# A change to a kernel

A Trainium2 kernel in raw Bass. Each change is traced through the code before it is run; then its result is given, and at the end why.

## The inputs

From the reference program:

~~~python
kernel_name = 'mk_decoder_postln_d1_seqx_r8_675d49'
~~~

The reference program's inputs, by name, type and shape:

~~~text
x: float32 [4, 256, 256]
itok_BxS_13_99985: int32 [4, 256]
ctx_2048: float32 [4, 256, 256]
L0_attn_q_proj: float32 [256, 256]
L0_attn_k_proj: float32 [256, 256]
L0_attn_v_proj: float32 [256, 256]
L0_attn_o_proj: float32 [256, 256]
L0_ffn_Wr: float32 [256, 4]
L0_ffn_br: float32 [4]
L0_ffn_Wg: float32 [4, 256, 1024]
L0_ffn_Wu: float32 [4, 256, 1024]
L0_ffn_Wd: float32 [4, 1024, 256]
~~~

## The kernel

This version passes the check below. Parts that the changes do not touch are left out, as marked.

~~~python
from contextlib import ExitStack
import numpy as np
import concourse.bass as bass
import concourse.mybir as mybir
F32, F16, BF16, I32, U8 = (mybir.dt.float32, mybir.dt.float16, mybir.dt.bfloat16, mybir.dt.int32,
                          mybir.dt.uint8)
ALU, ACT, AX = mybir.AluOpType, mybir.ActivationFunctionType, mybir.AxisListType
P = 128
B, S, D = 4, 256, 256
H, DK = 16, 16
E, F = 4, 1024
T = B * S
NT = T // P
# ... lines 14 to 16 left out
NS = NT + E - 1
NA = NT - TB
NSA = NA + E - 1
DENSE_AT = (3, 6)
assert NSA + TB == NS and len(DENSE_AT) == TB
# ... lines 22 to 27 left out
SLOT = 64
# ... lines 29 to 35 left out
W_SCALE = 256.0
# ... lines 37 to 52 left out
WARM_START, WARM_GAP = 30, 8
DOWN = 2 * NK * F
def build(nc, x_tok, xT, ids, wqkvT, woT, ctxT, Wr, br, Wf, out):
    ctx = ExitStack()
    with ctx:
# ... lines 58 to 68 left out
        X1 = sb("X1", [P, NT, ROW], F32)
# ... lines 70 to 72 left out
        before = sb("before", [P, P], F16)
# ... lines 74 to 84 left out
        ids_sb = sb("ids_sb", [P, NT], I32)
        ge = sb("ge", [P, E + 1, NT], F32)
# ... lines 87 to 89 left out
        over = sb("over", [P, E, NT], F32)
# ... lines 91 to 98 left out
        tile_i = sb("tile_i", [P, 2, NS], I32)
# ... lines 100 to 114 left out
        pick = sb("pick", [P, E, TB], F32)
# ... lines 116 to 118 left out
        at = [0]
# ... lines 120 to 140 left out
        QT = [QT0, QT1, wf_hi[:, tail:tail + H * S].rearrange("p (h t) -> p h t", h=H)]
        KT = [KT0, KT1, wf_hi[:, tail + H * S:].rearrange("p (h t) -> p h t", h=PAIRS)]
        Vs = carve([NT, VROW], F32)
# ... lines 144 to 154 left out
        at[0] = 0
# ... lines 156 to 168 left out
        at[0] = early_end
# ... lines 170 to 174 left out
        at[0] = batch_end
        late = [carve([CH], F32) for _ in range(LATE)]
        assert at[0] <= on_end
        first_hi.append(carve([NF, P], F16))
        first_lo.append(carve([NF, P], F16))
        first_hi.append(h_hi)
        first_lo.append(h_lo)
# ... lines 182 to 186 left out
        sorted2 = nc.dram_tensor("sorted2", [NSA * P, ROW], F32, kind="Internal").ap()
# ... lines 188 to 193 left out
        const_z, const_r, const_s, const_m, const_q2, row_z, fillrow = (sem(n) for n in (
            "const_z", "const_r", "const_s", "const_m", "const_q2", "row_z", "fillrow"))
# ... lines 196 to 205 left out
        link_v, link_g = sem("link_v"), sem("link_g")
        oh_rdy, cnt_rdy, cnt_sb, pos_rdy, tile_rdy = (sem(n) for n in ("oh_rdy", "cnt_rdy", "cnt_sb", "pos_rdy", "tile_rdy"))
        scat2, scat3 = sem("scat2"), sem("scat3")
        scat_out = [sem(f"scat_out{i}") for i in range(2)]
        ld2 = [sem(f"ld2_{i}") for i in range(NSA)]
# ... lines 211 to 215 left out
        oT_last, oT_hi_last, oT_lo_last, id_rdy, pick_rdy, scat3_sent = (sem(n) for n in (
            "oT_last", "oT_hi_last", "oT_lo_last", "id_rdy", "pick_rdy", "scat3_sent"))
# ... lines 218 to 236 left out
        def stacked_at(step):
            return 2 * TB + step // 2 if step % 2 == 0 and 2 * TB + step // 2 < NT else None
        def projected_at(step):
            return 2 * TB + (step + 1) // 2 if step % 2 == 1 and 2 * TB + (step + 1) // 2 < NT else None
# ... lines 241 to 284 left out
        def _(sp):
# ... lines 286 to 296 left out
            for scratch, rows in ((sorted2, NSA * P), (sorted3, NR3)):
                sp.dma_start(scratch.rearrange("(n p) d -> p n d", p=P),
                             fill[:, :].unsqueeze(1).to_broadcast([P, rows // P, ROW])).then_inc(filled, 16)
            def load(n):
# ... lines 301 to 305 left out
                elif n >= NCH - LATE:
                    sp.wait_ge(res1, NT)
# ... lines 308 to 314 left out
            def max_rows(b):
                sp.wait_ge(mT_done, b + 1)
                if b == 0:
                    sp.wait_ge(const_z, 1)
                    sp.wait_ge(const_q2, 2)
                row = 3 * DK
                rows = QT[b % 3][row:row + 1, :, :].rearrange("o h (t k r) -> o k (h t) r", t=TB, r=32)
# ... lines 322 to 334 left out
            sp.wait_ge(scat2, 16 * NA)
# ... lines 336 to 343 left out
            for i in range(NS):
                row = sp.value_load(row_i[0:1, i:i + 1], min_val=0, max_val=NR3 - P)
# ... lines 346 to 349 left out
        def _(pool):
            g = nc.gpsimd
            links = [0]
            def link(ins):
                links[0] += 1
                ins.then_inc(link_g, 1)
                pool.wait_ge(link_g, links[0])
            g.iota(tiles[:, :], pattern=[[1, NS]], base=0, channel_multiplier=0,
                   allow_small_or_imprecise_dtypes=True)
            g.iota(steps[:, :], pattern=[[P, NS]], base=0, channel_multiplier=0,
                   allow_small_or_imprecise_dtypes=True)
            g.iota(region[:, :], pattern=[[T, E]], base=0, channel_multiplier=0,
                   allow_small_or_imprecise_dtypes=True)
            g.memset(cnt[:, :, :], 0.0)
            g.memset(reset[:, :, :], 1.0)
            g.memset(reset_e[:, :, :], 1.0)
            g.memset(ones[:, :].bitcast(F32), float(np.array([0x3C003C00], np.uint32).view(np.float32)[0]))
            g.memset(identH[:, :].bitcast(F32), 0.0)
            link(g.memset(before[:, :].bitcast(F32), 0.0))
            g.memset(reset[:, :, 0:1], 0.0)
            g.memset(reset_e[:, :, 0:1], 0.0)
            g.affine_select(out=before[:, :], in_=before[:, :], compare_op=ALU.is_ge, fill=1.0,
                            base=0, pattern=[[-1, P]], channel_multiplier=1).then_inc(const_r, 1)
            for j in range(2):
                g.memset(Qs[j][:, :, 3, :], 0.0)
                g.memset(Ks[j][:, :, 3, :], 0.0)
            link(g.affine_select(out=identH[:, :], in_=identH[:, :], compare_op=ALU.not_equal, fill=1.0,
                                 base=0, pattern=[[-1, P]], channel_multiplier=1))
            for j in range(2):
                last = g.memset(Ks[j][:, :, 3, 0:1], 1.0)
            last.then_inc(const_s, 1)
            g.memset(identB[:, :].bitcast(F32), 0.0)
            g.memset(Vs[:, :, 0:H * VW].rearrange("p t (h c) -> p t h c", c=VW)[:, :, :, DK], 1.0)
            g.memset(Vs[:, :, H * VW:VROW], 0.0)
            link(g.memset(maskS[:, :, :].bitcast(F32), 0.0))
            g.affine_select(out=identB[:, :], in_=identB[:, :], compare_op=ALU.not_equal, fill=1.0,
                            base=0, pattern=[[-1, P]], channel_multiplier=1)
            g.affine_select(out=maskS[:, :, :], in_=maskS[:, :, :], compare_op=ALU.is_ge, fill=NEG,
                            base=0, pattern=[[0, G], [-1, P]], channel_multiplier=1).then_inc(const_m, 1)
            g.memset(identF[:, :], 0.0)
            link(g.memset(maskT[:, :, :].bitcast(F32), 0.0))
            g.affine_select(out=identF[:, :], in_=identF[:, :], compare_op=ALU.not_equal, fill=1.0,
                            base=0, pattern=[[-1, P]], channel_multiplier=1)
# ... lines 393 to 398 stand in the diff
            g.memset(QT[1][0:SLOT, 1::2, :].bitcast(F32), 0.0).then_inc(const_q2, 1)
            pool.wait_ge(const_q2, 2)
            link(g.memset(fill[:, :], 0.0))
            g.memset(fill[:, D:D + 1], PAD_TOKEN).then_inc(fillrow, 1)
            g.memset(minus_half[:, :], -0.5)
            g.memset(X1[:, :, D + 1:D + 2], 0.0)
            link(g.iota(X1[:, :, D], pattern=[[P, NT]], base=0, channel_multiplier=1,
                        allow_small_or_imprecise_dtypes=True))
            def inv_std(var, n, out_sem):
                link(g.tensor_scalar(veps[:, 0:n], var, EPS, None, ALU.add))
                g.tensor_tensor(rstd[:, 0:n], veps[:, 0:n], minus_half[:, 0:n], ALU.pow).then_inc(out_sem, 1)
            def scatter2(b):
                for j in range(TB):
                    tt = TB * b + j
                    pool.wait_ge(x1_rdy, tt + 1)
                    g.indirect_dma_start(sorted2[:, :], bass.IndirectOffsetOnAxis(ap=pos_i[:, tt:tt + 1], axis=0),
                                         X1[:, tt, :], None, bounds_check=NSA * P - 1,
                                         oob_is_err=False).then_inc(scat2, 16)
            pool.wait_ge(st_rdy, 2 * NG)
            g.memset(QT[0][DK * 2:SLOT, 1::2, :].bitcast(F32), 0.0).then_inc(row_z, 1)
            pool.wait_ge(filled, 32)
            pool.wait_ge(pos_rdy, 1)
            for b in range(B - 1):
                pool.wait_ge(mv1, TB * (b + 1))
                inv_std(mv[:, :, 1], TB, rs1)
                if b == 1:
                    for j, at_ in enumerate(DENSE_AT):
                        g.tensor_copy(XS[:, at_, D:D + 2], X1[:, NA + j, D:D + 2]).then_inc(id_rdy, 1)
                scatter2(b)
            for j in range(TB):
                tt = NA + j
                pool.wait_ge(mv1, tt + 1)
                link(g.tensor_scalar(veps[:, j:j + 1], mv[:, j, 1:2], EPS, None, ALU.add))
                g.tensor_tensor(rstd[:, j:j + 1], veps[:, j:j + 1], minus_half[:, 0:1], ALU.pow).then_inc(rs1, 1)
            def inv_std2(i):
                pool.wait_ge(mv2, i + 1)
                link(g.tensor_scalar(veps[:, i % 2:i % 2 + 1], mv[:, i % 2, 1:2], EPS, None, ALU.add))
                g.tensor_tensor(rstd[:, i % 2:i % 2 + 1], veps[:, i % 2:i % 2 + 1], minus_half[:, 0:1],
                                ALU.pow).then_inc(rs2, 1)
# ... lines 438 to 467 left out
        def _(act):
            a = nc.scalar
            def split_hi(n):
                src, arrived, value = staged(n)
                act.wait_ge(arrived, value)
                if ORDER[n] < NCTX:
                    act.wait_ge(proj_v, NT)
                a.activation(chunk_dst(ORDER[n], True), src, ACT.Copy, scale=W_SCALE).then_inc(c_hi, 1)
# ... lines 476 to 479 left out
            def proj_hi(tt):
# ... lines 481 to 489 left out
                a.activation(Ks[j][:, :, 0:3:2, :], qk[:, 1].unsqueeze(2).to_broadcast(rep), ACT.Copy,
                             scale=1 / W_SCALE).then_inc(qkv_hi, 1)
                a.activation(Qs[j][:, :, 0:2, :], qk[:, 0].unsqueeze(2).to_broadcast(rep), ACT.Copy,
                             scale=1 / W_SCALE).then_inc(qkv_hi, 1)
                if tt < NT - 1:
                    value_copy(tt)
            def value_copy(tt):
                act.wait_ge(proj_v, tt + 1)
                a.activation(v_heads(tt)[:, :, 0:DK],
                             ps[:, bank_v(tt), 0:D].rearrange("p (h c) -> p h c", h=H), ACT.Copy,
                             scale=1 / W_SCALE).then_inc(qkv_hi, 1)
            def q_odds(tt):
                b, j = divmod(tt, TB)
                act.wait_ge(qT_rdy, tt + 1)
                a.activation(QT[b % 3][SLOT:P, 1::2, j * P:(j + 1) * P],
                             ps16(bank_qT(tt), slice(SLOT, P)).rearrange("p (h t) -> p h t", h=PAIRS),
                             ACT.Copy).then_inc(q_odd, 1)
            x_split(0)
            for k in range(NK):
                act.wait_ge(in_wqkv[k], 16)
                a.activation(wqkv_hi[:, k], wqkv_st[:, k], ACT.Copy, scale=W_SCALE).then_inc(w_hi, 1)
# ... lines 511 to 542 left out
            a.activation(wo_hi, wo_st, ACT.Copy, scale=W_SCALE).then_inc(w_hi, 1)
            n = 0
            for step in range(STEPS):
# ... lines 546 to 555 left out
                if b == 1 and g == 2:
                    value_copy(NT - 1)
# ... lines 558 to 582 left out
            for s in range(NS + LOGIT_LAG):
# ... lines 584 to 593 left out
                if k is not None:
# ... lines 595 to 597 left out
                    a.activation(sg_s, ps[:, 1, 0:D], ACT.Silu, scale=1 / W_SCALE).then_inc(sg2, 1)
                if j is not None:
                    split_hi(n)
                    n += 1
                    for half in range(2):
# ... lines 603 to 605 left out
                        a.activation(sg[:, half * 512:(half + 1) * 512], ps[:, (1, 7)[half], :], ACT.Silu,
                                     scale=1 / W_SCALE).then_inc(bsg, 1)
# ... lines 608 to 647 left out
            def silu(i, half):
# ... lines 649 to 651 left out
                a.activation(sg[:, half * 512:(half + 1) * 512], ps[:, 2 * half, :], ACT.Silu,
                             scale=1 / W_SCALE).then_inc(sg3, 1)
# ... lines 654 to 680 left out
        def _(dve):
            v = nc.vector
            links = [0]
            def link(ins):
                links[0] += 1
                ins.then_inc(link_v, 1)
                dve.wait_ge(link_v, links[0])
            def split_lo(n):
                dve.wait_ge(c_hi, n + 1)
                v.scalar_tensor_tensor(out=chunk_dst(ORDER[n], False), in0=staged(n)[0], scalar=W_SCALE,
                                       in1=chunk_dst(ORDER[n], True), op0=ALU.mult,
                                       op1=ALU.subtract).then_inc(c_lo, 1)
            def slot_tiles(which, n):
                link(v.tensor_tensor(over[:, :, :], run[:, :, n - 1:n].to_broadcast([P, E, NT]),
                                     steps[:, 0:NT].unsqueeze(1).to_broadcast([P, E, NT]), ALU.is_gt))
                link(v.reduce_sum(nt_e[:, :], over[:, :, :], AX.X))
                link(v.tensor_tensor_scan(end_e[:, :], reset[:, 0, 1:1 + E], nt_e[:, :], 0.0, ALU.mult, ALU.add))
                link(v.tensor_tensor(tile_ge[:, :, :], tiles[:, :].unsqueeze(2).to_broadcast([P, NS, E - 1]),
                                     end_e[:, 0:E - 1].unsqueeze(1).to_broadcast([P, NS, E - 1]), ALU.is_ge))
                link(v.reduce_sum(tile_e[:, :], tile_ge[:, :, :], AX.X))
                v.tensor_copy(tile_i[:, which, :], tile_e[:, :]).then_inc(tile_rdy, 1)
            def running():
                link(v.tensor_tensor_scan(run[:, :, :].rearrange("p e i -> p (e i)"),
                                          reset[:, :, :].rearrange("p e i -> p (e i)"),
                                          cnt[:, :, :].rearrange("p e i -> p (e i)"), 0.0, ALU.mult, ALU.add))
            def counts():
                dve.wait_ge(cnt_rdy, 1)
                v.tensor_copy(cum[:, 0:NA, :], ps[:, 7, 0:NA * E].rearrange("p (i e) -> p i e", e=E))
                v.tensor_copy(cnt[:, :, 0:NA], ps[:, 7, 256:256 + NA * E].rearrange("p (i e) -> p e i", e=E)
                              ).then_inc(cnt_sb, 1)
            def slots():
                link(v.tensor_tensor(base_e[:, :], end_e[:, :], nt_e[:, :], ALU.subtract))
                link(v.tensor_tensor(run[:, :, 0:NA], run[:, :, 0:NA], cnt[:, :, 0:NA], ALU.subtract))
                link(v.scalar_tensor_tensor(out=run[:, :, 0:NA], in0=base_e[:, :].unsqueeze(2).to_broadcast([P, E, NA]),
                                            scalar=float(P), in1=run[:, :, 0:NA], op0=ALU.mult, op1=ALU.add))
                link(v.tensor_tensor(where[:, 0:NA, :], cum[:, 0:NA, :],
                                     run[:, :, 0:NA].rearrange("p e i -> p i e"), ALU.add))
                link(v.tensor_tensor(where[:, 0:NA, :], where[:, 0:NA, :], oh[:, 0:NA, :], ALU.mult))
                link(v.reduce_sum(pos[:, 0:NA], where[:, 0:NA, :], AX.X))
                v.tensor_copy(pos_i[:, 0:NA], pos[:, 0:NA]).then_inc(pos_rdy, 1)
            def logits(part):
# ... lines 722 to 730 left out
                v.tensor_tensor(lg[:, r, :], lg[:, r, :], top[:, r].unsqueeze(2).to_broadcast([P, n, E]),
                                ALU.subtract).then_inc(lg_sb, 1)
            def top_expert(part):
# ... lines 734 to 737 left out
                link(v.tensor_tensor_scan(where[:, r, :].rearrange("p i e -> p (i e)"),
                                          reset_e[:, r, :].rearrange("p i e -> p (i e)"),
                                          ohf[:, r, :].rearrange("p i e -> p (i e)"), 0.0, ALU.mult, ALU.add))
                link(v.scalar_tensor_tensor(out=ohf[:, r, :], in0=where[:, r, :], scalar=1.0, in1=ohf[:, r, :],
                                            op0=ALU.is_equal, op1=ALU.mult))
                v.tensor_tensor(oh[:, r, :], ohf[:, r, :], valid[:, r].unsqueeze(2).to_broadcast([P, n, E]),
                                ALU.mult).then_inc(oh_rdy, 1)
            def top_weight(part):
                r = slice(*PARTS[part])
                dve.wait_ge(ex_rdy, part + 1)
                v.tensor_scalar(off[:, r], valid[:, r], -NOWHERE, NOWHERE, ALU.mult, ALU.add)
                link(v.reduce_sum(top[:, r], ex[:, r, :], AX.X))
                link(v.reciprocal(top[:, r], top[:, r]))
                v.tensor_scalar(XS[:, r, D + 1], top[:, r], 1 / W_SCALE, None, ALU.mult).then_inc(w_rdy, 1)
            def places(part):
                first, last = PARTS[part]
                r, n = slice(first, last), last - first
                dve.wait_ge(cnt_rdy, part + 2)
                dve.wait_ge(scat2, 16 * NA)
                v.tensor_copy(cnt[:, :, r], ps[:, PART_BANK[part], 256:256 + n * E].rearrange("p (i e) -> p e i", e=E))
                link(v.tensor_tensor(cum[:, r, :], ps[:, PART_BANK[part], 0:n * E].rearrange("p (i e) -> p i e", e=E),
                                     region[:, :].unsqueeze(1).to_broadcast([P, n, E]), ALU.add))
                running()
                link(v.tensor_tensor(cum[:, r, :], cum[:, r, :], cnt[:, :, r].rearrange("p e i -> p i e"),
                                     ALU.subtract))
                link(v.tensor_tensor(where[:, r, :], cum[:, r, :],
                                     run[:, :, r].rearrange("p e i -> p i e"), ALU.add))
                link(v.tensor_tensor(where[:, r, :], where[:, r, :], oh[:, r, :], ALU.mult))
                link(v.reduce_sum(pos[:, r], where[:, r, :], AX.X))
                v.tensor_tensor(pos_i[:, r], pos[:, r], off[:, r], ALU.add).then_inc(pos_rdy, 1)
            def tile_rows():
                link(v.tensor_scalar(jump[:, :], nt_e[:, :], float(-P), float(T), ALU.mult, ALU.add))
                link(v.tensor_tensor(tile_ge[:, :, :], tile_ge[:, :, :],
                                     jump[:, 0:E - 1].unsqueeze(1).to_broadcast([P, NS, E - 1]), ALU.mult))
                link(v.reduce_sum(tile_row[:, :], tile_ge[:, :, :], AX.X))
                v.tensor_tensor(row_i[:, :], tile_row[:, :], steps[:, :], ALU.add).then_inc(row_rdy, 1)
            dve.wait_ge(in_ids, 16)
            v.memset(ge[:, 0, :], 1.0)
            v.memset(ge[:, E, :], 0.0)
            for e in range(1, E):
                ins = v.tensor_scalar(ge[:, e, :], ids_sb[:, :], float(e * VOCAB_PART), None, ALU.is_ge)
# ... lines 779 to 786 stand in the diff
                v.tensor_tensor(xTv_lo[:, :, t], xT_st[:, :, t], xTv_hi[:, :, t], ALU.subtract).then_inc(x_lo, 1)
            x_low(0)
            for k in range(NK):
# ... lines 790 to 803 stand in the diff
                for lo, src, hi in ((
                        (Ks[j][:, :, 1, :], qk[:, 1], Ks[j][:, :, 0, :]),
                        (Qs[j][:, :, 2, :], qk[:, 0], Qs[j][:, :, 0, :]))):
                    dve.wait_ge(qkv_hi, 3 * tt + 2)
                    v.scalar_tensor_tensor(out=lo, in0=src, scalar=1 / W_SCALE, in1=hi,
                                           op0=ALU.mult, op1=ALU.subtract).then_inc(qkv_lo, 1)
            def stacks(tt):
                b, j = divmod(tt, TB)
                dve.wait_ge(kT_rdy, tt + 1)
                v.tensor_copy(KT[b % 3][:, :, j * P:(j + 1) * P],
                              ps16(bank_kT(tt)).rearrange("p (h t) -> p h t", h=PAIRS)).then_inc(kT_done, 1)
                dve.wait_ge(qT_rdy, tt + 1)
                v.tensor_copy(QT[b % 3][0:SLOT, 0::2, j * P:(j + 1) * P],
                              ps16(bank_qT(tt), slice(0, SLOT)).rearrange("p (h t) -> p h t", h=PAIRS)
                              ).then_inc(q_even, 1)
            def maxima(b, g, between=None):
                n = NG * b + g
                dst = Mn[b % 2].rearrange("p (h t) -> p t h", t=TB)[:, :, G * g:G * (g + 1)]
                if g == 0 and b >= 2:
                    dve.wait_ge(mT_done, b - 1)
                dve.wait_ge(s_rdy, 2 * n + 1)
                v.tensor_reduce(dst[:, 0], ps[:, 0, :].rearrange("p (a k) -> p a k", a=G),
                                AX.X, ALU.max, negate=True).then_inc(maxed, 1)
                if between is not None:
                    between()
                dve.wait_ge(s_rdy, 2 * n + 2)
                v.tensor_reduce(dst[:, 1],
                                ps[:, 1:3, :].rearrange("p c (a k) -> p a c k", a=G),
                                AX.XY, ALU.max, negate=True).then_inc(maxed, 1)
            def max_T(b):
                dve.wait_ge(maxed, 2 * NG * (b + 1))
                if b >= 2:
                    dve.wait_ge(m_row, 64 * (b - 1))
                v.transpose(mT[b % 2], Mn[b % 2]).then_inc(mT_done, 1)
            def outputs(b, qt):
                o = ps[:, back_bank(b, qt), :].rearrange("p (h c) -> p h c", c=HEAD)
                dve.wait_ge(oS_rdy, TB * b + qt + 1)
                link(v.reciprocal(Or[:, qt, :], o[:, :, DK]))
                if qt == 0 and b >= 1:
                    dve.wait_ge(oT_rdy, b)
                v.tensor_tensor(On[:, qt, :].rearrange("p (h c) -> p h c", c=DK), o[:, :, 0:DK],
                                Or[:, qt, :].unsqueeze(2).to_broadcast([P, H, DK]), ALU.mult).then_inc(o_norm, 1)
            def o_lo(b):
                dve.wait_ge(oT_hi, b + 1)
                if b >= 1:
                    dve.wait_ge(wo_rdy, TB * b)
                v.tensor_tensor(OT_lo, ps[:, out_bank(b), :].rearrange("p (j k t) -> p j k t", j=TB, k=NK), OT_hi,
                                ALU.subtract).then_inc(oT_lo, 1)
            def residual(b):
                for j in range(TB):
                    tt = TB * b + j
                    dve.wait_ge(wo_rdy, TB * (b + 1))
                    dve.wait_ge(in_xtok, 16)
                    v.scalar_tensor_tensor(out=X1[:, tt, 0:D], in0=ps[:, project_bank(b), j * D:(j + 1) * D],
                                           scalar=1 / W_SCALE, in1=X1[:, tt, 0:D], op0=ALU.mult, op1=ALU.add).then_inc(res1, 1)
            def stats1(b):
                for j in range(TB):
                    tt = TB * b + j
                    dve.wait_ge(res1, tt + 1)
                    v.bn_stats(st[:, j, :], X1[:, tt, 0:D]).then_inc(bn1, 1)
                for j in range(TB):
                    tt = TB * b + j
                    dve.wait_ge(bn1, tt + 1)
                    if b >= 1 and j == 0:
                        dve.wait_ge(rs1, b)
                    v.bn_aggr(mv[:, j, :], st[:, j, :]).then_inc(mv1, 1)
            def norm1(b):
                dve.wait_ge(rs1, b + 1)
                for j in range(TB):
                    tt = TB * b + j
                    dve.wait_ge(mv1, tt + 1)
                    v.tensor_scalar(X1[:, tt, 0:D], X1[:, tt, 0:D], mv[:, j, 0:1], rstd[:, j:j + 1],
                                    ALU.subtract, ALU.mult).then_inc(x1_rdy, 1)
            proj_lo(0)
            proj_lo(1)
            stacks(0)
            stacks(1)
            maxima(0, 0)
            proj_lo(2)
            maxima(0, 1)
            maxima(0, 2)
            maxima(0, 3)
            max_T(0)
            x_low(2)
            proj_lo(3)
# ... lines 889 to 894 stand in the diff
            v.scalar_tensor_tensor(out=wo_lo, in0=wo_st, scalar=W_SCALE, in1=wo_hi,
                                   op0=ALU.mult, op1=ALU.subtract).then_inc(w_lo, 1)
            n = 0
            for step in range(STEPS):
                b, g = divmod(step, NG)
                if step + AHEAD < STEPS and step != EARLY + 1:
                    if 1 <= b < B - 1 and g == 1:
                        maxima(*divmod(step + AHEAD, NG), between=lambda: outputs(b - 1, 0))
                    else:
                        maxima(*divmod(step + AHEAD, NG))
                if 1 <= b < B - 1 and g == 1:
                    outputs(b - 1, 1)
                elif b == B - 1 and g == 1:
                    outputs(b - 1, 0)
                    outputs(b - 1, 1)
                    norm1(b - 2)
                    o_lo(b - 1)
                if step == EARLY:
                    maxima(B - 1, NG - 1)
                    max_T(B - 1)
                if g == 2 and b + 1 < B - 1:
                    max_T(b + 1)
                if b >= 1:
                    if g == project_at(b):
                        residual(b - 1)
                        stats1(b - 1)
                    elif g == 1 and b == B - 2:
                        norm1(b - 2)
                    elif b == B - 1 and g == 3:
                        norm1(b - 1)
                if stacked_at(step) is not None:
                    stacks(stacked_at(step))
                for _ in range(min(1, ATT_LO[step])):
                    split_lo(n)
                    n += 1
                if b == B - 2 and g == 2:
                    o_lo(b - 1)
                for _ in range(ATT_LO[step] - 1):
                    split_lo(n)
# ... lines 934 to 940 left out
            for j in range(TB):
# ... lines 942 to 944 left out
                v.tensor_tensor(OT_lo[:, j], ps[:, LAST_T[j], 0:D].rearrange("p (k t) -> p k t", k=NK), OT_hi[:, j],
                                ALU.subtract).then_inc(oT_lo_last, 1)
            def last_residual(j):
                tt = NT - TB + j
                dve.wait_ge(wo_rdy, tt + 1)
                v.scalar_tensor_tensor(out=X1[:, tt, 0:D], in0=ps[:, LAST_O[j], 0:D], scalar=1 / W_SCALE,
                                       in1=X1[:, tt, 0:D], op0=ALU.mult, op1=ALU.add).then_inc(res1, 1)
                dve.wait_ge(res1, tt + 1)
                v.bn_stats(st[:, j, :], X1[:, tt, 0:D]).then_inc(bn1, 1)
            def last_mean(j):
                tt = NT - TB + j
                dve.wait_ge(bn1, tt + 1)
                v.bn_aggr(mv[:, j, :], st[:, j, :]).then_inc(mv1, 1)
            def last_norm(j):
                dve.wait_ge(rs1, B + j)
                v.tensor_scalar(XS[:, DENSE_AT[j], 0:D], X1[:, NA + j, 0:D], mv[:, j, 0:1], rstd[:, j:j + 1],
                                ALU.subtract, ALU.mult).then_inc(x1_rdy, 1)
# ... lines 962 to 964 left out
            def dense_low(j, half):
                dve.wait_ge(bhhi, 2 * j + half + 1)
                v.tensor_tensor(h_lo[:, 4 * half:4 * half + 4], ps[:, (2, 7)[half], :].rearrange("p (k t) -> p k t", t=P),
                                h_hi[:, 4 * half:4 * half + 4], ALU.subtract).then_inc(bhlo, 1)
            inv = 1 / W_SCALE
            for s in range(NS + LOGIT_LAG):
# ... lines 971 to 977 left out
                if s < NS:
                    dve.wait_ge(a2hi, s + 1)
                    v.tensor_tensor(a_lo[s % 2], ps[:, 0, 0:D].rearrange("p (k t) -> p k t", k=NK),
                                    a_hi[s % 2], ALU.subtract).then_inc(a2lo, 1)
# ... lines 982 to 985 left out
                if k is not None:
# ... lines 987 to 989 left out
                    v.scalar_tensor_tensor(out=hh_s, in0=ps[:, 1, 0:D], scalar=inv, in1=sg_s,
                                           op0=ALU.mult, op1=ALU.mult).then_inc(h2, 1)
                if j is not None:
                    split_lo(n)
                    n += 1
                    dve.wait_ge(pick_rdy, 1)
                    for half in range(2):
# ... lines 997 to 999 left out
                        for e in (2 * half, 2 * half + 1):
                            last = v.scalar_tensor_tensor(
                                out=dense_h(j, e), in0=ps[:, (1, 7)[half], (e % 2) * D:(e % 2 + 1) * D],
                                scalar=pick[:, e, j:j + 1], in1=sg[:, e * D:(e + 1) * D], op0=ALU.mult, op1=ALU.mult)
# ... lines 1004 to 1006 left out
                if k is not None:
                    dve.wait_ge(h2hi, k + 1)
                    v.tensor_tensor(hs_lo, ps[:, 2, 0:D].rearrange("p (k t) -> p k t", k=NK),
                                    hs_hi, ALU.subtract).then_inc(h2lo, 1)
# ... lines 1011 to 1017 left out
                if 0 <= j < NS:
# ... lines 1019 to 1021 left out
                    v.scalar_tensor_tensor(out=res[j % 2], in0=ps[:, (3, 4)[j % 2], 0:D], scalar=inv,
                                           in1=XS[:, j, 0:D], op0=ALU.mult, op1=ALU.add).then_inc(r2, 1)
                i = s - 4
                if 0 <= i < NS:
                    dve.wait_ge(rs2, i + 1)
                    v.tensor_scalar(XS[:, i, 0:D], res[i % 2], mv[:, i % 2, 0:1], rstd[:, i % 2:i % 2 + 1],
                                    ALU.subtract, ALU.mult).then_inc(x2_rdy, 1)
# ... lines 1029 to 1038 left out
            slot_tiles(1, NS)
# ... lines 1040 to 1044 left out
            def x_lo3(i):
                dve.wait_ge(a3hi, i + 1)
                v.tensor_tensor(a_lo[i % 2], ps[:, 6, 0:D].rearrange("p (k t) -> p k t", k=NK),
                                a_hi[i % 2], ALU.subtract).then_inc(a3lo, 1)
            def gated(i, half):
# ... lines 1050 to 1054 left out
                v.scalar_tensor_tensor(out=hh[:, half * 512:(half + 1) * 512], in0=ps[:, 2 * half + 1, :], scalar=inv,
                                       in1=sg[:, half * 512:(half + 1) * 512],
                                       op0=ALU.mult, op1=ALU.mult).then_inc(h3, 1)
            def h_lo3(i, half):
                dve.wait_ge(h3hi, 2 * i + half + 1)
                hi, lo = h_of(i)
                v.tensor_tensor(lo[:, 4 * half:4 * half + 4],
                                hh[:, half * 512:(half + 1) * 512].rearrange("p (k t) -> p k t", t=P),
                                hi[:, 4 * half:4 * half + 4], ALU.subtract).then_inc(h3lo, 1)
            def statistics(i):
# ... lines 1065 to 1068 left out
                v.scalar_tensor_tensor(out=res[p], in0=ps[:, 7, 0:D], scalar=XS[:, i, D + 1:D + 2],
                                       in1=XS[:, i, 0:D], op0=ALU.mult, op1=ALU.add).then_inc(r3, 1)
# ... lines 1071 to 1075 left out
            def finish(i):
# ... lines 1077 to 1079 left out
                v.tensor_scalar(fin[p], res[p], mv[:, p, 0:1], rstd[:, p:p + 1],
                                ALU.subtract, ALU.mult).then_inc(f3, 1)
# ... lines 1082 to 1112 left out
        def _(pe):
            t = nc.tensor
            def count(bank, first, last):
                n = (last - first) * E
                onehot = oh[:, first:last, :].rearrange("p i e -> p (i e)")
                t.matmul(ps[:, bank, 0:n], before[:, :], onehot, start=True, stop=True)
# ... lines 1119 to 1124 left out
            def keep_warm(n, moving, bank=6):
                for _ in range(n):
                    t.matmul(ps[:, bank, 0:moving.shape[-1]], ones[:, :], moving, start=True, stop=True)
            pe.wait_ge(const_r, 1)
            pe.wait_ge(oh_rdy, 1)
            count(7, 0, NA)
            def qkv(tt):
# ... lines 1132 to 1136 left out
                if tt < NT - 1:
                    value_product(tt)
            def value_product(tt):
# ... lines 1140 to 1142 left out
                if tt == NT - 1:
# ... lines 1144 to 1161 left out
            def scores(b, g):
                n = NG * b + g
                q, k = QT[b % 3], KT[b % 3]
# ... lines 1165 to 1194 left out
            def scores_T(b, g):
                n = NG * b + g
                q, k = QT[b % 3], KT[b % 3]
# ... lines 1198 to 1218 left out
                if n >= 1:
                    pe.wait_ge(o_sb, n)
                for kt in range(TB):
                    for i in range(G):
                        at_ = (G * g + i) * VW
                        q = Pf[n % 2][:, 0:2, i * P:(i + 1) * P] if kt == 0 else Pf[n % 2][:, 2, i * P:(i + 1) * P]
                        last = t.matmul(ps[i * HEAD:(i + 1) * HEAD, 6, kt * P:S], Vs[:, TB * b + kt, at_:at_ + HEAD], q,
                                        start=kt == 0, stop=kt == TB - 1, tile_position=(0, i * HEAD))
                last.then_inc(av_rdy, 1)
            def out_S(b, qt):
                pe.wait_ge(o_sb, NG * (b + 1))
                if back_bank(b, qt) == 7:
                    if qt == 1:
                        pe.wait_ge(o_norm, TB * b + 1)
                    elif b == 0:
                        pe.wait_ge(q_even, NT - 1)
                        pe.wait_ge(q_odd, NT - 1)
                    else:
                        pe.wait_ge(res1, TB * b)
                elif b == B - 2:
                    pe.wait_ge(maxed, 2 * NG * B)
                for g in range(NG):
                    last = t.transpose(ps[:, back_bank(b, qt), g * P:(g + 1) * P],
                                       OS[(NG * b + g) % RINGO][:, qt * P:(qt + 1) * P], identF[:, :])
                last.then_inc(oS_rdy, 1)
            def out_T(b):
                pe.wait_ge(o_norm, TB * (b + 1))
                for j in range(TB):
                    for k in range(NK):
                        last = t.transpose(ps[:, out_bank(b), j * D + k * P:j * D + (k + 1) * P],
                                           On[:, j, k * P:(k + 1) * P], identF[:, :])
                last.then_inc(oT_rdy, 1)
            def out_project(b):
                pe.wait_ge(oT_lo, b + 1)
                if b == 0:
                    pe.wait_ge(w_lo, NK + 1)
                    pe.wait_ge(q_even, NT)
                    pe.wait_ge(q_odd, NT)
                for j in range(TB):
# ... lines 1258 to 1264 stand in the diff
            pe.wait_ge(cnt_sb, 1)
            qkv(1)
# ... lines 1267 to 1272 stand in the diff
            scores(0, 1)
            qkv(3)
# ... lines 1275 to 1291 stand in the diff
                    pe.wait_ge(const_m, 2)
                    pe.wait_ge(const_q2, 2)
                    for e in (kT_done, q_even, q_odd):
                        pe.wait_ge(e, 2 * TB)
                if step != 1:
                    scores_T(b, g)
                if b == B - 1 and g == 1:
                    out_S(b - 1, 0)
                    out_S(b - 1, 1)
                if b == B - 2 and g == 2:
                    out_T(b - 1)
                elif b == 1 and g == 2:
                    value_product(NT - 1)
                if step == 0:
                    scores(1, 0)
                    scores_T(0, 1)
                if step + AHEAD < STEPS and step != EARLY + 1:
                    scores(*divmod(step + AHEAD, NG))
                if 1 <= b < B - 1 and g == 1:
                    out_S(b - 1, 0)
                if b == B - 1 and g == project_at(b):
                    out_project(b - 1)
                if step >= 1:
                    values(step - 1)
                if 1 <= b < B - 1 and g == 1:
                    out_S(b - 1, 1)
                elif b == B - 1 and g == 1:
                    out_T(b - 1)
                if step == EARLY:
                    scores(B - 1, NG - 1)
                if 1 <= b < B - 1 and g == project_at(b):
                    out_project(b - 1)
                if stacked_at(step) is not None:
                    pe.wait_ge(maxed, 2 * (step + AHEAD) + 1)
                    stack_T(stacked_at(step))
                if projected_at(step) is not None:
                    pe.wait_ge(x_lo, projected_at(step) // TB + 1)
                    pe.wait_ge(maxed, 2 * (step + AHEAD) + 1)
                    qkv(projected_at(step))
                if b == 1 and g == 1:
                    out_T(b - 1)
            values(STEPS - 1)
            out_S(B - 1, 0)
            out_S(B - 1, 1)
            for j in range(TB):
                if j == 0:
                    pe.wait_ge(o_norm, TB * B - 1)
                    pe.wait_ge(res1, NT - TB)
                else:
                    pe.wait_ge(o_norm, TB * B)
                for k in range(NK):
                    last = t.transpose(ps[:, LAST_T[j], k * P:(k + 1) * P], On[:, j, k * P:(k + 1) * P], identF[:, :])
                last.then_inc(oT_last, 1)
            for j in range(TB):
                pe.wait_ge(oT_lo_last, j + 1)
                three(ps[:, LAST_O[j], 0:D], lambda k: OT_hi[:, j, k], lambda k: OT_lo[:, j, k],
                      lambda k: wo_hi[:, k], lambda k: wo_lo[:, k], NK).then_inc(wo_rdy, 1)
            def selected(w, k, expert):
                return w[:, bass.ds(expert * (NK * D) + k * D, D)]
            def every(w, half, k):
                return w[:, :].rearrange("p (e k d) -> p e k d", e=E, k=NK)[:, 2 * half:2 * half + 2, k, :]
            def dense_T(j, half):
                pe.wait_ge(bh, 2 * j + half + 1)
                for c in range(4):
                    rows = dense_h(j, 2 * half + c // NK)
# ... lines 1357 to 1363 stand in the diff
                    if k is not None:
                        pe.wait_ge(ld2[k], 16)
                    else:
                        pe.wait_ge(x1_rdy, NA + dense_of(s) + 1)
                    if s >= 1:
                        pe.wait_ge(a2lo, s)
                    for k in range(NK):
                        last = t.transpose(ps[:, 0, k * P:(k + 1) * P], XS[:, s, k * P:(k + 1) * P], identF[:, :])
                    last.then_inc(a2T, 1)
                i = s - 1
                k, j = (sorted_of(i), dense_of(i)) if 0 <= i < NS else (None, None)
                if k is not None or j is not None:
                    pe.wait_ge(a2lo, i + 1)
                    if i == 0:
                        pe.wait_ge(c_lo, CTX_AT + NCTX)
                    elif dense_of(i - 1) is None:
                        pe.wait_ge(h2, sorted_before(i))
                    else:
                        pe.wait_ge(bh, 2 * dense_before(i) - 1)
                if k is not None:
                    three(ps[:, 1, 0:D], lambda k: a_hi[i % 2][:, k], lambda k: a_lo[i % 2][:, k],
                          lambda c: selected(ctx_hi, c, experts[k]), lambda c: selected(ctx_lo, c, experts[k]),
                          NK).then_inc(z_rdy, 1)
                if j is not None:
                    for half in range(2):
                        if half == 1 and j >= 1:
                            pe.wait_ge(bhlo, 2 * j)
                        three(ps[:, (1, 7)[half], :].rearrange("p (e d) -> p e d", e=2),
                              lambda k: a_hi[i % 2][:, k], lambda k: a_lo[i % 2][:, k],
                              lambda c: every(ctx_hi, half, c), lambda c: every(ctx_lo, half, c),
                              NK).then_inc(bz, 1)
                i = s - 2
                k, j = (sorted_of(i), dense_of(i)) if 0 <= i < NS else (None, None)
                if i >= 1 and i < NS:
                    if dense_of(i - 1) is None:
                        pe.wait_ge(h2lo, sorted_before(i))
                    else:
                        pe.wait_ge(bhlo, 2 * dense_before(i) - 1)
                if k is not None:
                    pe.wait_ge(h2, k + 1)
# ... lines 1404 to 1411 left out
                if i == 1:
                    pe.wait_ge(res1, NT)
                elif i >= 2 and i < NS:
                    pe.wait_ge(r2, i - 1)
                if k is not None:
                    pe.wait_ge(h2lo, k + 1)
                    three(ps[:, (3, 4)[i % 2], 0:D], lambda k: hs_hi[:, k], lambda k: hs_lo[:, k],
                          lambda c: selected(ctx_hi, c, experts[k]), lambda c: selected(ctx_lo, c, experts[k]),
# ... lines 1420 to 1453 left out
            def expert_of(i):
                e = pe.value_load(tile_i[0:1, 1, i:i + 1], min_val=0, max_val=E - 1)
# ... lines 1456 to 1502 left out
            keep_warm(2 * WARM_GAP, wf_hi[:, 0:512])
            pe.wait_ge(tile_rdy, 2)
            bases = [expert_of(0)]
            pe.wait_ge(scat3, 16 * NS)
            keep_warm(WARM_GAP // 2 + 2, wf_hi[:, 0:512])
# ... lines 1508 to 1510 left out
            keep_warm(WARM_GAP // 2, wf_hi[:, 0:512], bank=4)
            for i in range(NS):
                pe.wait_ge(a3lo, i + 1)
                gate_up(i, 0, bases[i])
                if i + 1 < NS:
                    x_T3(i + 1)
                    bases.append(expert_of(i + 1))
# ... lines 1518 to 1525 left out
def kernel(x, itok_BxS_13_99985, ctx_2048, L0_attn_q_proj, L0_attn_k_proj, L0_attn_v_proj, L0_attn_o_proj,
# ... lines 1527 to 1538 left out
    arrays = {
        "x_tok": chunked(xf),
        "xT": chunked(xf.T),
        "ids": np.asarray(itok_BxS_13_99985).reshape(NT, P).T,
# ... lines 1543 to 1557 left out
~~~

## The check

Each version is built for the chip and then run in the instruction-level simulator with its race detector on. The run must end, and the outputs must be finite and agree with the reference within bounds. A version can fail by a data race, a semaphore race, a deadlock, NaN or inf, wrong values, a read of memory that it has not written, or a refusal by the build. The simulator fills memory that was never written with NaN and refuses most reads of bytes that still belong to an earlier tile.

## Change 1, to the kernel above

~~~diff
--- before.py
+++ after.py
@@ -393,6 +393,9 @@
             g.affine_select(out=maskT[:, :, :], in_=maskT[:, :, :], compare_op=ALU.is_ge, fill=NEG,
                             base=0, pattern=[[0, G], [1, P]], channel_multiplier=-1).then_inc(const_m, 1)
             pool.wait_ge(const_m, 2)
+            link(g.memset(QT[0][SLOT:P, 0::2, :].bitcast(F32), 0.0))
+            g.memset(QT[0][0:SLOT, 1::2, :].bitcast(F32), 0.0).then_inc(const_z, 1)
+            pool.wait_ge(const_z, 1)
             link(g.memset(QT[2][SLOT:P, 0::2, :].bitcast(F32), 0.0))
             g.memset(QT[2][0:SLOT, 1::2, :].bitcast(F32), 0.0).then_inc(const_q2, 1)
             link(g.memset(QT[1][SLOT:P, 0::2, :].bitcast(F32), 0.0))
@@ -779,8 +782,10 @@
             link(ins)
             v.tensor_tensor(oh[:, 0:NA, :].rearrange("p i e -> p e i"), ge[:, 0:E, 0:NA], ge[:, 1:E + 1, 0:NA],
                             ALU.subtract).then_inc(oh_rdy, 1)
-            link(v.tensor_tensor(pick[:, :, :], ge[:, 0:E, NA:NT], ge[:, 1:E + 1, NA:NT], ALU.subtract))
-            v.tensor_scalar(pick[:, :, :], pick[:, :, :], 1 / W_SCALE, None, ALU.mult).then_inc(pick_rdy, 1)
+            counts()
+            dve.wait_ge(cnt_sb, 1)
+            running()
+            slot_tiles(0, NA)
             def x_low(b):
                 dve.wait_ge(x_hi, b + 1)
                 t = slice(b * S, (b + 1) * S)
@@ -790,14 +795,7 @@
                 dve.wait_ge(w_hi, k + 1)
                 v.scalar_tensor_tensor(out=wqkv_lo[:, k], in0=wqkv_st[:, k], scalar=W_SCALE, in1=wqkv_hi[:, k],
                                        op0=ALU.mult, op1=ALU.subtract).then_inc(w_lo, 1)
-            counts()
-            v.memset(QT[0][SLOT:P, 0::2, :].bitcast(F32), 0.0)
-            v.memset(QT[0][0:SLOT, 1::2, :].bitcast(F32), 0.0).then_inc(const_z, 1)
             x_low(1)
-            dve.wait_ge(cnt_sb, 1)
-            running()
-            slot_tiles(0, NA)
-            slots()
             def proj_lo(tt):
                 j = tt % 2
                 qk = ps[:, bank_qk(tt), :].rearrange("p (s h c) -> p s h c", s=2, h=H)
@@ -889,6 +887,9 @@
             stacks(2)
             proj_lo(2 * TB)
             stacks(3)
+            link(v.tensor_tensor(pick[:, :, :], ge[:, 0:E, NA:NT], ge[:, 1:E + 1, NA:NT], ALU.subtract))
+            v.tensor_scalar(pick[:, :, :], pick[:, :, :], 1 / W_SCALE, None, ALU.mult).then_inc(pick_rdy, 1)
+            slots()
             x_low(3)
             maxima(1, 0)
             dve.wait_ge(w_hi, NK + 1)
@@ -1258,7 +1259,12 @@
                     last = three(ps[:, project_bank(b), j * D:(j + 1) * D], lambda k: OT_hi[:, j, k], lambda k: OT_lo[:, j, k],
                                  lambda k: wo_hi[:, k], lambda k: wo_lo[:, k], NK)
                     last.then_inc(wo_rdy, 1)
-            keep_warm(WARM_START, before[:, :])
+            keep_warm(WARM_START // 2, before[:, :])
+            pe.wait_ge(tile_rdy, 1)
+            experts = []
+            for k in range(NSA):
+                experts.append(pe.value_load(tile_i[0:1, 0, k:k + 1], min_val=0, max_val=E - 1))
+                keep_warm(WARM_START // 10, before[:, :])
             pe.wait_ge(x_lo, 1)
             pe.wait_ge(w_lo, NK)
             qkv(0)
@@ -1267,6 +1273,7 @@
             stack_T(0)
             stack_T(1)
             pe.wait_ge(const_m, 1)
+            pe.wait_ge(const_z, 1)
             scores(0, 0)
             pe.wait_ge(x_lo, 2)
             qkv(2)
@@ -1275,17 +1282,10 @@
             scores(0, 2)
             stack_T(2)
             scores(0, 3)
-            experts = []
-            def expert_numbers(n):
-                for k in range(len(experts), n):
-                    experts.append(pe.value_load(tile_i[0:1, 0, k:k + 1], min_val=0, max_val=E - 1))
-            pe.wait_ge(tile_rdy, 1)
-            expert_numbers(4)
             pe.wait_ge(x_lo, 3)
             pe.wait_ge(maxed, 2 * NG - 1)
             qkv(2 * TB)
             stack_T(3)
-            expert_numbers(NSA)
             for step in range(STEPS):
                 b, g = divmod(step, NG)
                 if step == 0:
@@ -1357,7 +1357,6 @@
                     last = t.transpose(ps[:, (2, 7)[half], c * P:(c + 1) * P], rows[:, (c % NK) * P:(c % NK + 1) * P],
                                        identF[:, :])
                 last.then_inc(bhT, 1)
-            expert_numbers(NSA)
             for s in range(NS + LOGIT_LAG):
                 if s < NS:
                     k = sorted_of(s)
~~~

### Trace

1. The diff in order.
   - Pool: two memsets of QT[0] (`[SLOT:P, 0::2]` and `[0:SLOT, 1::2]`), incrementing link_g and const_z, with a wait on const_z, placed before the QT[2] memsets.
   - DVE start: the `pick` computation leaves; `counts()`, the cnt_sb wait, `running()` and `slot_tiles(0, NA)` move in ahead of `x_low(0)`. They touch bank 7, cum, cnt, run, over, nt_e, end_e, tile_ge, tile_e, tile_i and tile_rdy.
   - DVE after the wqkv_lo loop: these calls, the DVE memsets of QT[0] and `slots()` go.
   - DVE after `stacks(3)`: `pick` (pick_rdy) and `slots()` (pos, pos_i, pos_rdy) arrive.
   - PE start: warm-up halved; a tile_rdy wait; nine value_loads, each followed by warm matmuls in bank 6.
   - PE before `scores(0, 0)`: a new const_z wait.
   - PE: `expert_numbers` and its three calls go.

2. Pool memsets of QT[0]. The first is in `link(...)`, so Pool waits for its completion before the second, and only the second does `.then_inc(const_z, 1)`. Hence const_z = 1 means both halves are zero. The next `pool.wait_ge(const_z, 1)` is met by its own increment. The link counter is a Python count raised together with the increment, so later targets shift by one consistently. Operands are SBUF, starting at partitions 64 and 0, of the same form as the QT[1] and QT[2] memsets, and 256 fp16 columns give an even count for `bitcast(F32)`. GpSimd touches no PSUM here.

3. Does anything else write those bytes at the same time? DVE `stacks` writes `QT[0][0:SLOT, 0::2, ...]`; ACT `q_odds` writes `QT[..][SLOT:P, 1::2, ...]`. The memsets take partitions 64..127 of even heads and 0..63 of odd heads. For head slot 0: copy on 0..63, zero on 64..127. For slot 1: zero on 0..63, copy on 64..127. The sets are disjoint, so losing the DVE program order between memset and stacks costs nothing on the write side.

4. Who reads or rewrites the zeros? PE scores read the full 128 partitions of QT[0]. Formerly the order came through DVE: memset, then `stacks`, then q_even. That chain is gone, and `pe.wait_ge(const_z, 1)` right before `scores(0, 0)` replaces it; PE is in order for all later scores and scores_T of batch 0. SP's `max_rows(0)` touches partition 48 of QT[0] after `sp.wait_ge(const_z, 1)`, which still holds with Pool as the incrementer. The later Pool memset of `QT[0][DK * 2:SLOT, 1::2]` follows st_rdy on the same engine, after const_z was waited. Batch 3 reuses QT[0]; its copies hit only the other halves. No reader is left open.

5. Could QT0's storage hold something earlier that the DVE position protected? The old memset came after the last wqkv_lo instruction; the new one can run much sooner. The carve lines for QT0 are left out, so this cannot be closed by a printed line. What is printed is that QT[1], Vs (itself from `carve`) and Qs/Ks are zeroed by Pool with no wait on loads. It stays a residual risk.

6. DVE at the start. `counts()` waits for cnt_rdy 1. PE issues `count(7, 0, NA)` after const_r and oh_rdy; oh_rdy is incremented by the instruction just before on DVE, and const_r by Pool with no outside wait. The increment inside `count` is in left-out lines, but nothing of it changed. So PE never needs a later DVE step to give cnt_rdy: no cycle.

7. Data for the early block. The constants `reset`, `tiles`, `steps` and the zeroed `cnt` come from Pool instructions issued before or up to const_r; PE's wait on const_r precedes cnt_rdy, the same path as before the change. `run` over NA..NT-1 is fed by cnt zeros. cum and cnt copies: the second increments cnt_sb and DVE waits on it before `running()`. `running()` links the scan; inside `slot_tiles(0, NA)`, run[:, :, 5] is read, and each step is linked. The final tensor_copy writes tile_i[:, 0, :] and raises tile_rdy to 1. This is sound. x_low(0) is delayed, which only moves time.

8. Does `slots()` find its inputs intact after the gap? It reads end_e, nt_e, run, cnt, cum and oh. Between `slot_tiles(0, NA)` and `slots()` DVE runs x_low, wqkv_lo, proj_lo, stacks, maxima, max_T and the two `pick` instructions. None of these names is written there; the rewriters (`places`, `top_expert`, `slot_tiles(1, NS)`) come far later. Completion of run, end_e and nt_e was already waited by link; cum and cnt by cnt_sb; oh through PE's oh_rdy and cnt_rdy. Every input has an order.

9. `pick` moved: ge rows were completed by the earlier `link(ins)`, and ge has its own sb tensor with no later writer printed. The subtraction is linked before the in-place multiply. Its consumer is `dve.wait_ge(pick_rdy, 1)` in the dense part, well after. The value is unchanged.

10. pos_rdy comes later. Pool waits st_rdy 2*NG, filled 32, then pos_rdy 1, and only afterwards makes rs1. Would DVE or PE need rs1 before `slots()`? Before it, DVE needs, beside its own increments, in_ids, cnt_rdy, x_hi, w_hi, qkv_hi, kT_rdy, qT_rdy and s_rdy for batch 0. `proj_lo(2 * TB)` needs PE's qkv(4), waiting x_lo 3 and maxed 7; x_low(2) and all eight batch 0 maxima precede it on DVE. `stacks(3)` needs PE's stack_T(3), issued right after qkv(4). None goes through rs1 or scat2. The first norm1 comes later in the step loop. The chain advances.

11. PE loads. keep_warm(15) with `before`, wait tile_rdy 1, then nine loads (NT=8, TB=2, NA=6, NSA=9). tile_rdy needs steps 6 and 7, whose only PE input is the count already issued ahead. Each read tile_i[0:1, 0, k] is covered by the wait; slot_tiles(1) later writes index 1, so there is no clash. Nine values were live across the step loop before as well, so register pressure does not peak higher; they are merely held over a stretch of static addresses.

12. Bank 6. `WARM_START // 10` is 3, so 27 more matmuls besides 15. All are N=128, `start=True`, issued before qkv(0) at the place where 30 stood. The moving operand `before` and `ones` come after const_r. DVE's concurrent PSUM reads are of bank 7 in `counts()`, a different bank, as the PSUM page of the Trainium skill requires. Bank 7's next PE use still follows `pe.wait_ge(cnt_sb, 1)`.

13. Removed calls. At the dense stage `expert_numbers(NSA)` would loop over an empty range, so its absence changes nothing; `experts` is defined before the s loop. The printed uses `experts[k]` stay at k <= 8.

14. Weighing. No printed line yields a race, a cycle or stale bytes. The riskiest new access is Pool's early zeroing of QT[0]: its readers are closed by `pe.wait_ge(const_z, 1)` before `scores(0, 0)` and SP's own wait; only the unseen placement of QT0 leaves doubt. The forecast is that the version passes.

Verdict before the run: it passes the check (chance of passing: 88 in 100).

### Result

The version passed the check. It also gave the right result on a Trainium2 chip.

## Why change 1 passed

A near version failed with a data race:

~~~text
RaceCondition: Serialization hazard (Pool instruction with Q7 core 4 writing SBUF partitions 64-79 then Pool instruction with Q7 core 0 writing SBUF partitions 64-79): the earlier instruction is Pool instruction #34 and engine Pool is only synchronized with Pool instructions through #32 when the current instruction issues; two Q7 cores both reading, or both writing, the same 16 SBUF partitions at the same time can corrupt data and hang the Pool engine (seen on trn2 hardware). Make the Pool engine wait for the earlier instruction's completion before it issues the current one.
Earlier instruction:
[cut]
~~~

From that version to this one:

~~~diff
--- before.py
+++ after.py
@@ -393,7 +393,8 @@
             g.affine_select(out=maskT[:, :, :], in_=maskT[:, :, :], compare_op=ALU.is_ge, fill=NEG,
                             base=0, pattern=[[0, G], [1, P]], channel_multiplier=-1).then_inc(const_m, 1)
+            pool.wait_ge(const_m, 2)
             link(g.memset(QT[0][SLOT:P, 0::2, :].bitcast(F32), 0.0))
             g.memset(QT[0][0:SLOT, 1::2, :].bitcast(F32), 0.0).then_inc(const_z, 1)
-            pool.wait_ge(const_m, 2)
+            pool.wait_ge(const_z, 1)
             link(g.memset(QT[2][SLOT:P, 0::2, :].bitcast(F32), 0.0))
             g.memset(QT[2][0:SLOT, 1::2, :].bitcast(F32), 0.0).then_inc(const_q2, 1)
@@ -1273,4 +1274,5 @@
             stack_T(1)
             pe.wait_ge(const_m, 1)
+            pe.wait_ge(const_z, 1)
             scores(0, 0)
             pe.wait_ge(x_lo, 2)
~~~

The easiest place to break is the new pair of Pool memsets. `g.affine_select(out=maskT[:, :, :], ...)` starts at partition 0 and spans 128 partitions, so core 4 writes partitions 64-79. `link(g.memset(QT[0][SLOT:P, 0::2, :].bitcast(F32), 0.0))` starts at partition 64, so its core 0 writes the same 16 partitions. Different bytes do not help. The rule, stated by the message, is that two Q7 cores may not both write the same 16 SBUF partitions at once. The Trainium skill's GPSIMD engine page adds that consecutive Pool instructions are no barrier between cores.

In this version `pool.wait_ge(const_m, 2)` stands between the two instructions, and the second increment of const_m belongs to the maskT select itself. The near version had that wait after both QT[0] memsets. The `link` around the first memset waits only after issuing it. The message's pair, core 4 and then core 0 on 64-79, fits these lines; instruction #34 is likely the maskT select, since the operands are cut. In the kernel before the change the same wait stood ahead of the QT[2] memset that starts at 64.

The moved hunk also adds `pool.wait_ge(const_z, 1)` before the QT[2] memsets. The QT[0] memset it waits for covers partitions 0-63 and the next covers 64-127, so these two do not overlap. Dropping that wait alone was not run.

The trace in hindsight. The forecast was right. Steps 3, 4, 6 and 10 carried it: disjoint halves, ordered readers, and no cycle through cnt_rdy or rs1. The recounts hold: NSA 9, 9 × 3 = 27 warm matmuls, maxed 7 from four maxima calls, partition 48 for the row. The gap is in step 2: it checked the memsets' semaphores and operands but never the Pool neighbour ahead, so `pool.wait_ge(const_m, 2)`, the line the near version misplaced, goes unnamed. Step 5 rested on the left-out QT0 carve; the pass and the correct chip run settle that doubt for this version. Step 6 also leaned on the left-out increment inside `count`.

To carry over. A wait placed after the inserted instruction does not order the pair.
